# A change to a kernel

A Trainium2 kernel in raw Bass. Each change is traced through the code before it is run; then its result is given, and at the end why.

## The inputs

The reference program's inputs, by name, type and shape:

~~~text
x: float32 [8, 30, 30, 512]
L0_conv_w_q: float32 [512, 512]
L0_conv_b_q: float32 [512]
L0_conv_w_k: float32 [512, 512]
L0_conv_b_k: float32 [512]
L0_conv_w_v: float32 [512, 512]
L0_conv_b_v: float32 [512]
L0_conv_w_o: float32 [512, 512]
L0_conv_b_o: float32 [512]
L0_conv_dist_bias: float32 [60, 8]
L0_conv_dir_bias: float32 [16, 8]
L0_conv_ln1_g: float32 [512]
L0_conv_ln1_b: float32 [512]
L0_conv_w1: float32 [512, 2048]
L0_conv_b1: float32 [2048]
L0_conv_w2: float32 [2048, 512]
L0_conv_b2: float32 [512]
L0_conv_ln2_g: float32 [512]
L0_conv_ln2_b: float32 [512]
~~~

## The kernel

This version passes the check below. Parts that the changes do not touch are left out, as marked.

~~~python
from contextlib import ExitStack
import concourse.bass as bass
from concourse import mybir
F32 = mybir.dt.float32
F32R = mybir.dt.float32r
I32 = mybir.dt.int32
ALU = mybir.AluOpType
ACT = mybir.ActivationFunctionType
P = 128
IMAGES, GRID, D = 8, 30, 512
S = GRID * GRID
NH = 8
DK = D // NH
FF = 2048
KC = D // P
PAIRS = NH // 2
# ... lines 17 to 19 left out
ROWS = 4
TILE = ROWS * GRID
TILES = -(-GRID // ROWS)
LAST = S - (TILES - 1) * TILE
SPAD = TILES * TILE
HALF = S // 2
SHIFTS = GRID + ROWS * (TILES - 1) + 2
UROWS, UCOLS = SHIFTS + ROWS - 1, 2 * GRID - 1
WINDOW = SHIFTS * GRID
# ... lines 29 to 35 stand in the diff
        def sem(name):
            return ctx.enter_context(nc.semaphore(name))
        CH = 413
        NCH = UROWS * UCOLS // CH
        assert NCH * CH == UROWS * UCOLS
# ... lines 41 to 58 stand in the diff
            def _(sp):
# ... lines 60 to 89 stand in the diff
                    dve.wait_ge(u_ready, j + 1)
                    nc.vector.tensor_copy(u_sb[:, j * CH:(j + 1) * CH], u_ps[0:NH, j % 4, 0:CH]).then_inc(u_copied, 1)
                n = 0
                for i in range(2):
# ... lines 94 to 104 stand in the diff
                for j in range(NCH):
                    if j >= 4:
# ... lines 107 to 113 stand in the diff
        def ps(name):
# ... lines 115 to 155 stand in the diff
        turned = sem("turned")
# ... lines 157 to 181 stand in the diff
                for counted in from_one:
                    sp.sem_inc(counted, 1)
# ... lines 184 to 295 stand in the diff
                            if t == 0 and c is not None:
                                stage(b, 0, c)
                            if t == 0 and h:
# ... lines 299 to 321 stand in the diff
                    top = (SHIFTS - ROWS + 1 - ROWS * t) * GRID + GRID - 1
                    nc.vector.tensor_tensor_reduce(s1[0:TILE, :, 0:HALF], s1[0:TILE, :, 0:HALF], window(h, TILE, top),
                                                   1.0, -3e38, ALU.add, ALU.max, maxima[:, t:t + 1]).then_inc(maxed, 1)
                def spread_max(b, h):
                    dve.wait_ge(turned, b * NH + (h + 1))
                    a = s1[0:TILES, 0:1, 0:TILE].to_broadcast([TILES, TILES, TILE])
# ... lines 328 to 343 stand in the diff
                            first_max(b, 0, i)
# ... lines 345 to 353 stand in the diff
                                first_max(b, h + 1, before)
                            add_bias(b, h, t)
# ... lines 356 to 387 stand in the diff
                    mm.then_inc(v_ready, 1)
                    for i in between[1:]:
                        first_scores(b, 0, i)
                def first_scores(b, h, t):
# ... lines 392 to 398 stand in the diff
                        pe.wait_ge(maxed, b * STEPS + (TILES * h + t))
                    for n in range(2):
                        mm = nc.tensor.matmul(s1[0:TILE, n, 0:HALF], q_hi2[0:DK, s, t * TILE:(t + 1) * TILE],
                                              k_hilo[0:DK, s, n * HALF:(n + 1) * HALF], start=True, stop=True)
                    mm.then_inc(first_ready, 1)
                def turn_max(b, h):
                    pe.wait_ge(maxed, b * STEPS + TILES * (h + 1))
                    nc.tensor.matmul(s1[0:TILES, 0, 0:TILE], maxima[:, :], ident[:, :], start=True, stop=True)\
                      .then_inc(turned, 1)
                def scores(b, h, t):
                    s, m, i = h % 2, tile_rows(t), TILES * h + t
                    if t == 0:
                        pe.wait_ge(lo_split, b * NH + (h + 2))
                        pe.wait_ge(max_spread, b * NH + (h + 2))
# ... lines 413 to 419 stand in the diff
                                         start=True, stop=False)
                    for n in range(2):
                        q = slice(n * HALF, (n + 1) * HALF)
                        mm = nc.tensor.matmul(st[i % 2][0:m, n, 0:HALF], k_hi1[:, s, t * TILE:t * TILE + m], q_lom[:, s, q],
                                              start=False, stop=True)
# ... lines 425 to 444 stand in the diff
                        if t == TURN_V:
                            turn_max(b, 0)
# ... lines 447 to 453 stand in the diff
                                turn_max(b, h + 1)
                            if before is not N:
                                first_scores(b, h + 1, before)
# ... lines 457 to 462 left out
                            for u in range(2 if t == TILES - 1 else 1 if t and len(late) > PV_LAG else 0):
                                weigh_values(b, *late.pop(0), h + 1, between if not u else N)
                            if t == 1 and c is not None:
# ... lines 466 to 471 stand in the diff
TT = SUB * SUBS
NT = TOKENS // TT
NEWTON = 3
RSQRT_MAGIC = 0x5F3759DF
def feed_forward(nc, dram):
    with ExitStack() as ctx:
        def sb(name, shape, dt=F32):
            return ctx.enter_context(nc.sbuf_tensor(name, shape, dt))
        def ps(name, shape):
            return ctx.enter_context(nc.psum_tensor(name, shape, F32))
        def sem(name):
            return ctx.enter_context(nc.semaphore(name))
# ... lines 484 to 490 left out
        ident = sb("ident2", [SUB, SUB])
# ... lines 492 to 506 left out
        sums = sb("sums_sb", [P, NH * TOKENS // P])
# ... lines 508 to 523 left out
        x_landed = [sem("x_landed_even"), sem("x_landed_odd")]
# ... lines 525 to 559 left out
        with nc.Block() as block:
            @block.sync
            def _(sp):
                def load_context(t, c):
# ... lines 564 to 566 left out
                    sp.sem_inc(sp_passed, 1)
# ... lines 568 to 573 left out
                def load_x(t, u, e):
                    sp.wait_ge(out_stored[e], u * 16)
                    sp.dma_start(res[:, e], dram["x"][bass.ds(t * TT, TT), :].rearrange("(s p) n -> p s n", p=SUB))\
                      .then_inc(x_landed[e], 16)
                def load_weights(n):
                    name, to, begin, end = weights[n]
                    with sp.Fori(begin, end) as k:
                        sp.dma_start(to[1][:, bass.ds(k, 1)].rearrange("p a n -> p (a n)").bitcast(F32),
                                     dram[name][bass.ds(k * P, P), :]).then_inc(weights_landed[n], 16)
                def front(t, u, e):
                    sp.dma_start(sums[:, :], dram["sums"].rearrange("h (a n) -> (h a) n", a=P // NH)).then_inc(sums_landed, 16)
                    load_weights(0)
                    for row, name in ((bo_row, "b_o"), (g1_row, "ln1_g"), (be1_row, "ln1_b"), (g2_row, "ln2_g"),
                                      (be2_row, "ln2_b"), (b2_row, "b2")):
                        sp.dma_start(row[:, :], dram[name].to_broadcast([SUB, D])).then_inc(rows_landed, 16)
                    for col, name in ((b1_col, "b1"), (g1_col, "ln1_g_col"), (be1_col, "ln1_b_col")):
                        sp.dma_start(col[:, :], dram[name]).then_inc(rows_landed, 16)
# ... lines 591 to 619 left out
            def _(pool):
# ... lines 621 to 648 left out
                def first(t, u, e):
                    nc.gpsimd.memset(ident[:, :], 0.0).then_inc(ident_set, 1)
                    pool.wait_ge(ident_set, 1)
                    nc.gpsimd.affine_select(out=ident[:, :], in_=ident[:, :], compare_op=ALU.not_equal, fill=1.0,
                                            base=0, pattern=[[-1, SUB]], channel_multiplier=1).then_inc(ident_set, 1)
# ... lines 654 to 713 left out
            def _(dve):
# ... lines 715 to 748 left out
                def h_lower(t, f):
                    dve.wait_ge(h_hi, t * FC + (f + 1))
                    nc.vector.tensor_tensor(h_t[1][:, f % 2], g[:, f % 2], h_t[0][:, f % 2].bitcast(F32),
                                            ALU.subtract).then_inc(h_split, 1)
# ... lines 753 to 757 left out
                def weights_lower(n):
                    dve.wait_ge(weights_hi, n + 1)
                    _, to, begin, end = weights[n]
                    nc.vector.tensor_tensor(to[1][:, begin:end], to[1][:, begin:end].bitcast(F32),
                                            to[0][:, begin:end].bitcast(F32), ALU.subtract).then_inc(weights_lo, 1)
                def front(t, u, e):
                    dve.wait_ge(sums_landed, 16)
                    nc.vector.reciprocal(sums[:, :], sums[:, :]).then_inc(inverted, 1)
# ... lines 766 to 807 left out
            def _(pe):
                PASSES = ((0, 0), (0, 1), (1, 0))
                def project_out(t, e, s):
# ... lines 811 to 813 left out
                    for k in range(KC):
                        for x, w in PASSES:
                            mm = nc.tensor.matmul(z_ps[0:SUB, s, :], parts_t[e][x][:, k, s * SUB:(s + 1) * SUB], wo[w][:, k, :],
                                                  start=(k + x + w == 0), stop=(k == KC - 1 and x == 1))
                    mm.then_inc(z_ready, 1)
                def turn(t, e, c):
# ... lines 820 to 823 left out
                    for s in range(SUBS):
                        mm = nc.tensor.transpose(z_ps[:, c % SUBS, s * SUB:(s + 1) * SUB], res[:, e, s, c * P:(c + 1) * P],
                                                 ident[:, :])
                    mm.then_inc(turned, 1)
                def widen(t, e, f):
# ... lines 829 to 831 left out
                    for k in range(KC):
                        for x, w in ((0, 0), (1, 0), (0, 1)):
                            mm = nc.tensor.matmul(h_ps[:, f % 2, 0:TT], w1[w][:, k, f * P:(f + 1) * P], parts_t[e][x][:, k, :],
                                                  start=(k + x + w == 0), stop=(k == KC - 1 and w == 1))
                    mm.then_inc(h_ready, 1)
                def narrow(t, f, first_tile):
# ... lines 838 to 842 left out
                    for s in range(SUBS):
                        for x, w in PASSES:
                            mm = nc.tensor.matmul(y_ps[0:SUB, s, :], h_t[x][:, f % 2, s * SUB:(s + 1) * SUB], w2[w][:, f, :],
                                                  start=(f + x + w == 0), stop=(f == FC - 1 and x == 1))
                    mm.then_inc(y_step, 1)
# ... lines 848 to 854 left out
                def body(t, u, e, has_prev, has_next):
                    for f in range(FC):
# ... lines 857 to 863 left out
                        if OUT_AT <= f < OUT_AT + SUBS and has_next:
                            project_out(t + 1, 1 - e, f - OUT_AT)
                    narrow(t, FC - 1, not has_prev)
# ... lines 867 to 877 stand in the diff
    r, c = np.indices((UROWS, UCOLS))
    dh = (GRID + 1 - r).astype(np.float64)
    dw = (GRID - 1 - c).astype(np.float64)
# ... lines 881 to 887 left out
def kernel(**inputs):
# ... lines 889 to 904 left out
        arrays[name + "_col"] = columns(name)
    nc = bacc.Bacc("TRN2", target_bir_lowering=False, num_devices=1)
# ... lines 907 to 912 stand in the diff
    build(nc, dram)
    got = run_bass_kernel_spmd(nc, [arrays], core_ids=[0])
    return got.results[0]["out"].reshape(IMAGES, GRID, GRID, D)
~~~

## The check

Each version is built for the chip and then run in the instruction-level simulator with its race detector on. The run must end, and the outputs must be finite and agree with the reference within bounds. A version can fail by a data race, a semaphore race, a deadlock, NaN or inf, wrong values, a read of memory that it has not written, or a refusal by the build. The simulator fills memory that was never written with NaN and refuses most reads of bytes that still belong to an earlier tile.

## Change 1, to the kernel above

~~~diff
--- before.py
+++ after.py
@@ -29,7 +29,7 @@
 SCALE = DK ** -0.5
 def tile_rows(t):
     return TILE if t < TILES - 1 else LAST
-def prepare_tables(nc, dram, bias, wv_hi, wv_lo):
+def prepare(nc, dram, x_hi, x_lo, v_hi, k_hi1, q_hi2, ident, spread):
     with ExitStack() as ctx:
         def sb(name, shape, dt=F32):
             return ctx.enter_context(nc.sbuf_tensor(name, shape, dt))
@@ -41,18 +41,20 @@
         table = sb("table", [DISTS + DIRS, NH])
         onehot = sb("onehot", [DISTS + DIRS, UROWS * UCOLS])
         u_sb = sb("u_sb", [NH, UROWS * UCOLS])
-        raw = sb("raw", [P, 3, KC, D])
         qk_split = sb("qk_split", [P, PAIRS, 2, 2, KC, P], F32R)
+        wv_split = sb("wv_split", [P, 2, KC, D], F32R)
         u_ps = ctx.enter_context(nc.psum_tensor("u_ps", [P, 4, 512], F32))
         table_landed = sem("table_landed")
-        raw_landed = sem("raw_landed")
+        raw_landed = [sem("wq_landed"), sem("wk_landed"), sem("wv_landed")]
+        first_x_landed = sem("first_x_landed")
         u_ready = sem("u_ready")
         u_copied = sem("u_copied")
         skew_stored = sem("skew_stored")
-        bias_landed = sem("bias_landed")
+        x_hi_done = sem("first_x_hi")
         w_hi_done = sem("w_hi_done")
         w_lo_done = sem("w_lo_done")
-        qk_stored = sem("qk_stored")
+        split_stored = sem("split_stored")
+        constant_step = sem("constant_step")
         u_view = u_sb[:, :].rearrange("h (r c) -> h r c", c=UCOLS)
         with nc.Block() as block:
             @block.sync
@@ -60,30 +62,38 @@
                 sp.dma_start(table[0:DISTS, :], dram["dist_bias"]).then_inc(table_landed, 16)
                 sp.dma_start(table[DISTS:DISTS + DIRS, :], dram["dir_bias"]).then_inc(table_landed, 16)
                 sp.dma_start(onehot[:, :], dram["displacement_onehot"]).then_inc(table_landed, 16)
-                for i, name in enumerate(("w_q", "w_k", "w_v")):
-                    sp.dma_start(raw[:, i], dram[name].rearrange("(k p) n -> p k n", p=P)).then_inc(raw_landed, 16)
+                for i, name in enumerate(("w_q", "w_k")):
+                    for k in range(KC):
+                        sp.dma_start(qk_split[:, :, i, 1, k].bitcast(F32),
+                                     dram[name][k * P:(k + 1) * P, :].rearrange("p (c n) -> p c n", c=PAIRS))\
+                          .then_inc(raw_landed[i], 16)
+                sp.dma_start(wv_split[:, 1].bitcast(F32), dram["w_v"].rearrange("(k p) n -> p k n", p=P)).then_inc(raw_landed[2], 16)
+                with sp.Fori(0, KC) as k:
+                    sp.dma_start(x_lo[:, bass.ds(k, 1)].rearrange("p a n -> p (a n)").bitcast(F32),
+                                 dram["x_t"][bass.ds(k * P, P), 0:S]).then_inc(first_x_landed, 16)
                 sp.wait_ge(u_copied, NCH)
                 for w in range(GRID):
                     sp.dma_start(dram["skew"][:, w].rearrange("h (r c) -> h r c", c=GRID),
                                  u_view[:, :, GRID - 1 - w:2 * GRID - 1 - w]).then_inc(skew_stored, 16)
                 sp.wait_ge(skew_stored, 16 * GRID)
-                for a in range(ROWS):
-                    o = (ROWS - 1 - a) * GRID
-                    sp.dma_start(bias[a * GRID:(a + 1) * GRID, :, :],
-                                 dram["skew"][:, :, o:o + WINDOW].rearrange("h w n -> w h n")).then_inc(bias_landed, 16)
-                sp.wait_ge(bias_landed, 16 * ROWS)
             @block.scalar
             def _(act):
-                act.wait_ge(raw_landed, 48)
                 for i in range(2):
+                    act.wait_ge(raw_landed[i], 16 * KC)
                     for c in range(PAIRS):
-                        nc.scalar.activation(qk_split[:, c, i, 0], raw[:, i, :, c * P:(c + 1) * P],
+                        nc.scalar.activation(qk_split[:, c, i, 0], qk_split[:, c, i, 1].bitcast(F32),
                                              ACT.Copy).then_inc(w_hi_done, 1)
-                nc.scalar.activation(wv_hi[:, :, :], raw[:, 2], ACT.Copy).then_inc(w_hi_done, 1)
-                act.wait_ge(w_lo_done, 2 * PAIRS)
+                act.wait_ge(raw_landed[2], 16)
+                nc.scalar.activation(wv_split[:, 0], wv_split[:, 1].bitcast(F32), ACT.Copy).then_inc(w_hi_done, 1)
+                act.wait_ge(first_x_landed, 16 * KC)
+                for k in range(KC):
+                    nc.scalar.activation(x_hi[:, k], x_lo[:, k].bitcast(F32), ACT.Copy).then_inc(x_hi_done, 1)
+                act.wait_ge(w_lo_done, 2 * PAIRS + 1)
                 act.dma_start(dram["qk_weights"].rearrange("c p n -> p c n"),
-                              qk_split[:, :, :, :, :, :].rearrange("p c i s k n -> p c (i s k n)").bitcast(F32)).then_inc(qk_stored, 16)
-                act.wait_ge(qk_stored, 16)
+                              qk_split[:, :, :, :, :, :].rearrange("p c i s k n -> p c (i s k n)").bitcast(F32)).then_inc(split_stored, 16)
+                act.dma_start(dram["v_weights"], wv_split[:, :, :, :].rearrange("p s k n -> p (s k n)").bitcast(F32))\
+                   .then_inc(split_stored, 16)
+                act.wait_ge(split_stored, 32)
             @block.vector
             def _(dve):
                 for j in range(NCH):
@@ -94,11 +104,32 @@
                     for c in range(PAIRS):
                         n += 1
                         dve.wait_ge(w_hi_done, n)
-                        nc.vector.tensor_tensor(qk_split[:, c, i, 1], raw[:, i, :, c * P:(c + 1) * P],
+                        nc.vector.tensor_tensor(qk_split[:, c, i, 1], qk_split[:, c, i, 1].bitcast(F32),
                                                 qk_split[:, c, i, 0].bitcast(F32), ALU.subtract).then_inc(w_lo_done, 1)
                 dve.wait_ge(w_hi_done, n + 1)
-                nc.vector.tensor_tensor(wv_lo[:, :, :], raw[:, 2], wv_hi[:, :, :].bitcast(F32),
+                nc.vector.tensor_tensor(wv_split[:, 1], wv_split[:, 1].bitcast(F32), wv_split[:, 0].bitcast(F32),
                                         ALU.subtract).then_inc(w_lo_done, 1)
+                for k in range(KC):
+                    dve.wait_ge(x_hi_done, k + 1)
+                    nc.vector.tensor_tensor(x_lo[:, k], x_lo[:, k].bitcast(F32), x_hi[:, k].bitcast(F32), ALU.subtract)
+            @block.gpsimd
+            def _(pool):
+                nc.gpsimd.memset(ident[:, :], 0.0).then_inc(constant_step, 1)
+                nc.gpsimd.memset(spread[:, :, :], -1.0).then_inc(constant_step, 1)
+                pool.wait_ge(constant_step, 2)
+                nc.gpsimd.affine_select(out=ident[:, :], in_=ident[:, :], compare_op=ALU.not_equal, fill=1.0,
+                                        base=0, pattern=[[-1, TILE]], channel_multiplier=1).then_inc(constant_step, 1)
+                flat = spread[:, :, :].rearrange("p a n -> p (a n)")
+                nc.gpsimd.affine_select(out=flat, in_=flat, compare_op=ALU.is_ge, fill=0.0, base=0,
+                                        pattern=[[1, SPAD]], channel_multiplier=-TILE).then_inc(constant_step, 1)
+                pool.wait_ge(constant_step, 4)
+                nc.gpsimd.affine_select(out=flat, in_=flat, compare_op=ALU.is_ge, fill=0.0, base=TILE - 1,
+                                        pattern=[[-1, SPAD]], channel_multiplier=TILE)
+                for t in range(TILES):
+                    nc.gpsimd.memset(v_hi[:, t, :, DK:DK + 1].bitcast(F32), 1.0)
+                nc.gpsimd.memset(q_hi2[:, :, S:SPAD].bitcast(F32), 0.0).then_inc(constant_step, 1)
+                pool.wait_ge(constant_step, 5)
+                nc.gpsimd.memset(k_hi1[DK:DK + TILES, :, :].bitcast(F32), 1.0)
             @block.tensor
             def _(pe):
                 pe.wait_ge(table_landed, 48)
@@ -107,7 +138,7 @@
                         pe.wait_ge(u_copied, j - 3)
                     nc.tensor.matmul(u_ps[0:NH, j % 4, 0:CH], table[:, :], onehot[:, j * CH:(j + 1) * CH],
                                      start=True, stop=True).then_inc(u_ready, 1)
-def attention(nc, dram, bias, wv_hi, wv_lo, images):
+def attention(nc, dram, images, x_hi, x_lo, v_hi, k_hi1, q_hi2, ident, spread):
     with ExitStack() as ctx:
         def sb(name, shape, dt=F32):
             return ctx.enter_context(nc.sbuf_tensor(name, shape, dt))
@@ -115,41 +146,40 @@
             return ctx.enter_context(nc.psum_tensor(name, [P, 2, 512], F32))
         def sem(name):
             return ctx.enter_context(nc.semaphore(name))
-        x_raw = sb("x_raw", [P, 2, S])
-        x_hi = sb("x_hi", [P, KC, S], F32R)
-        x_lo = sb("x_lo", [P, KC, S], F32R)
+        bias = sb("bias", [TILE, NH, WINDOW])
         w_qk = sb("w_qk", [P, 2, 2, KC, P], F32R)
-        v = sb("v", [TILE, TILES, PAIRS, 3, DK])
+        v_lo = sb("v_lo", [TILE, TILES, D], F32R)
         probs = sb("probs", [TILE, 3, S])
-        q_f = sb("q_f", [P, 2, S])
-        k_f = sb("k_f", [P, 2, S])
-        q_hi2 = sb("q_hi2", [P, 2, SPAD], F32R)
+        p_parts = sb("p_parts", [P, 6, S], F32R)
+        wv = p_parts[:, :, :].rearrange("p a n -> p (a n)")[:, 0:2 * KC * D]
+        q_f = sb("q_f", [P, S])
+        k_f = sb("k_f", [P, S])
         k_hilo = sb("k_hilo", [P, 2, S], F32R)
-        k_hi1 = sb("k_hi1", [DK + TILES, 2, S], F32R)
         q_lom = sb("q_lom", [DK + TILES, 2, SPAD], F32R)
-        ctx_sb = sb("ctx_sb", [P, 2, S])
+        ctx_sb = sb("ctx_sb", [DK + 1, S])
         maxima = sb("maxima", [TILE, TILES])
         b_qk = sb("b_qk", [P, 2, PAIRS])
         bv = sb("bv", [TILE, D])
-        ident = sb("ident", [TILE, TILE])
-        spread = sb("spread", [TILES, TILES, TILE])
         st = [ps("st0"), ps("st1")]
         s1 = ps("s1")
         ct = ps("ct")
-        x_landed = [sem("x_landed0"), sem("x_landed1")]
+        x_landed = sem("x_landed")
+        x_upper_done = sem("x_upper_done")
         x_split = sem("x_split")
         wqk_landed = sem("wqk_landed")
+        wv_landed = sem("wv_landed")
         small_landed = sem("small_landed")
-        constants_set = sem("constants_set")
+        bias_landed = sem("bias_landed")
         qk_ready = sem("qk_ready")
         qk_staged = sem("qk_staged")
         head_hi = sem("head_hi")
         hi_copied = sem("hi_copied")
+        q_lo_done = sem("q_lo_done")
         lo_split = sem("lo_split")
-        pool_step = sem("pool_step")
-        pool_passed = sem("pool_passed")
         v_ready = sem("v_ready")
         v_staged = sem("v_staged")
+        v_upper_done = sem("v_upper_done")
+        v_split = sem("v_split")
         first_ready = sem("first_ready")
         first_seen = sem("first_seen")
         maxed = sem("maxed")
@@ -157,25 +187,46 @@
         max_spread = sem("max_spread")
         scores_ready = sem("scores_ready")
         biased = sem("biased")
+        p_upper_done = sem("p_upper_done")
         exped = sem("exped")
+        split_by_pool = sem("split_by_pool")
+        split_by_dve = sem("split_by_dve")
         pv_done = sem("pv_done")
         ctx_copied = sem("ctx_copied")
-        ctx_stored = [sem("ctx_stored0"), sem("ctx_stored1")]
+        ctx_stored = sem("ctx_stored")
         STEPS = NH * TILES
         N = None
-        FIRST = {True: [(N, N, N), (N, N, N), (N, 0, N), (1, N, N), (2, N, 3), (4, N, 5), (6, N, 7), (N, N, N)],
+        FIRST = {True: [(N, N, N), (N, N, N), (N, N, N), (N, 0, 1), (2, N, 3), (4, N, 5), (6, N, 7), (N, N, N)],
                  False: [(N, N, N), (N, 0, N), (1, N, N), (2, N, 3), (4, N, N), (5, N, 6), (7, N, N), (N, N, N)]}
         FIRST_V = [[], [], [0, 1], [2, 3], [4, 5], [6, 7], [], []]
         TURN_V = 6
         PV_LAG = 2
+        DVE_TILES = (1, 4)
+        QK_LOWER_AT = 3
         def halves(a):
             return a.rearrange("p (t n) -> p t n", t=2)
         def window(h, rows, top):
             stop = top - S
             return halves(bias[0:rows, h, top:(stop if stop >= 0 else None):-1])
-        def stages_pair(h):
-            return h // 2 + 1 if h % 2 == 0 and h // 2 + 1 < PAIRS else None
-        from_one = [x_split, qk_ready, v_ready, lo_split, max_spread, scores_ready, biased, pv_done, ctx_copied, *ctx_stored]
+        def pair_after(h):
+            return (h + 1) // 2 if h % 2 and h + 1 < NH else None
+        def wait_split(eng, b, s):
+            t = s % TILES
+            mine = [u for u in range(TILES) if (u in DVE_TILES) == (t in DVE_TILES)]
+            count = s // TILES * len(mine) + mine.index(t) + 1
+            eng.wait_ge(split_by_dve if t in DVE_TILES else split_by_pool, b * (NH * len(mine)) + (count + 1))
+        def lower_probs(eng, ops, b, h, t):
+            s, m = TILES * h + t, tile_rows(t)
+            eng.wait_ge(exped, b * STEPS + (s + 1))
+            eng.wait_ge(pv_done, b * STEPS + (s - 1 if s >= 3 else 1))
+            ops.tensor_tensor(p_parts[0:m, 3 + s % 3], probs[0:m, s % 3], p_parts[0:m, s % 3].bitcast(F32), ALU.subtract)\
+               .then_inc(split_by_dve if t in DVE_TILES else split_by_pool, 1)
+        def each_image(eng, image):
+            with eng.Fori(0, images - 1) as b:
+                image(b, True)
+            image(images - 1, False)
+        from_one = [x_split, qk_ready, v_ready, lo_split, max_spread, scores_ready, biased, pv_done, ctx_copied,
+                    ctx_stored, split_by_dve, split_by_pool]
         with nc.Block() as block:
             @block.sync
             def _(sp):
@@ -184,112 +235,123 @@
         with nc.Block() as block:
             @block.sync
             def _(sp):
+                def load_pair(c):
+                    sp.dma_start(w_qk[:, :, :, :, :].rearrange("p i s k n -> p (i s k n)").bitcast(F32),
+                                 dram["qk_weights"][c]).then_inc(wqk_landed, 16)
+                def load_v_weights():
+                    sp.dma_start(wv.bitcast(F32), dram["v_weights"]).then_inc(wv_landed, 16)
                 sp.dma_start(b_qk[:, 0], dram["b_q"]).then_inc(small_landed, 16)
                 sp.dma_start(b_qk[:, 1], dram["b_k"]).then_inc(small_landed, 16)
                 sp.dma_start(bv[:, :], dram["b_v"].to_broadcast([TILE, D])).then_inc(small_landed, 16)
-                with sp.Fori(0, images) as b:
-                    for k in range(KC):
-                        if k >= 2:
-                            sp.wait_ge(x_split, b * KC + (k - 1 + 1))
-                        else:
-                            sp.wait_ge(x_split, b * KC + 1)
-                        sp.dma_start(x_raw[:, k % 2, :], dram["x_t"][k * P:(k + 1) * P, bass.ds(b * S, S)])\
-                          .then_inc(x_landed[k % 2], 16)
-                    for c in range(PAIRS):
+                with sp.Fori(0, 1):
+                    load_pair(0)
+                    load_v_weights()
+                for a in range(ROWS):
+                    o = (ROWS - 1 - a) * GRID
+                    sp.dma_start(bias[a * GRID:(a + 1) * GRID, :, :],
+                                 dram["skew"][:, :, o:o + WINDOW].rearrange("h w n -> w h n")).then_inc(bias_landed, 16)
+                def image(b, has_next):
+                    for c in range(1, PAIRS):
                         sp.wait_ge(qk_ready, b * (2 * PAIRS) + (2 * c + 1))
-                        sp.dma_start(w_qk[:, :, :, :, :].rearrange("p i s k n -> p (i s k n)").bitcast(F32),
-                                     dram["qk_weights"][c]).then_inc(wqk_landed, 16)
+                        load_pair(c)
+                    if has_next:
+                        sp.wait_ge(v_ready, b * TILES + (TILES + 1))
+                        sp.wait_ge(qk_ready, b * (2 * PAIRS) + (2 * PAIRS + 1))
+                        load_pair(0)
+                        with sp.Fori(0, KC) as k:
+                            sp.dma_start(x_lo[:, bass.ds(k, 1)].rearrange("p a n -> p (a n)").bitcast(F32),
+                                         dram["x_t"][bass.ds(k * P, P), bass.ds(b * S + S, S)]).then_inc(x_landed, 16)
+                        sp.wait_ge(pv_done, b * STEPS + (STEPS + 1))
+                        load_v_weights()
+                each_image(sp, image)
             @block.gpsimd
             def _(pool):
-                nc.gpsimd.memset(ident[:, :], 0.0).then_inc(pool_step, 1)
-                nc.gpsimd.memset(spread[:, :, :], -1.0).then_inc(pool_step, 1)
-                pool.wait_ge(pool_step, 2)
-                nc.gpsimd.affine_select(out=ident[:, :], in_=ident[:, :], compare_op=ALU.not_equal, fill=1.0,
-                                        base=0, pattern=[[-1, TILE]], channel_multiplier=1).then_inc(pool_step, 1)
-                flat = spread[:, :, :].rearrange("p a n -> p (a n)")
-                nc.gpsimd.affine_select(out=flat, in_=flat, compare_op=ALU.is_ge, fill=0.0, base=0,
-                                        pattern=[[1, SPAD]], channel_multiplier=-TILE).then_inc(pool_step, 1)
-                pool.wait_ge(pool_step, 4)
-                nc.gpsimd.affine_select(out=flat, in_=flat, compare_op=ALU.is_ge, fill=0.0, base=TILE - 1,
-                                        pattern=[[-1, SPAD]], channel_multiplier=TILE).then_inc(pool_step, 1)
-                for t in range(TILES):
-                    nc.gpsimd.memset(v[:, t, :, 1, :], 1.0).then_inc(pool_step, 1)
-                pool.wait_ge(pool_step, 5 + TILES)
-                nc.gpsimd.memset(q_hi2[:, :, S:SPAD].bitcast(F32), 0.0).then_inc(pool_step, 1)
-                pool.wait_ge(pool_step, 6 + TILES)
-                nc.gpsimd.memset(k_hi1[DK:DK + TILES, :, :].bitcast(F32), 1.0).then_inc(pool_step, 1)
-                pool.wait_ge(pool_step, 7 + TILES)
-                nc.gpsimd.engine_nop().then_inc(constants_set, 1)
-                base = 7 + TILES
-                per = KC + NH
-                with pool.Fori(0, images) as b:
-                    pool.wait_ge(qk_ready, b * (2 * PAIRS) + 1)
-                    pool.wait_ge(v_ready, b * TILES + 1)
-                    for k in range(KC):
-                        pool.wait_ge(x_landed[k % 2], (b * (KC // 2) + (k // 2 + 1)) * 16)
-                        pool.sem_inc(pool_passed, 1)
-                        nc.gpsimd.tensor_copy(x_hi[:, k], x_raw[:, k % 2]).then_inc(pool_step, 1)
-                        pool.wait_ge(pool_step, b * per + (base + k + 1))
-                        nc.gpsimd.tensor_tensor(x_lo[:, k], x_raw[:, k % 2], x_hi[:, k].bitcast(F32),
-                                                ALU.subtract).then_inc(x_split, 1)
-                        pool.wait_ge(x_split, b * KC + (k + 2))
+                def lower_qk(b, h):
+                    s, r = h % 2, DK * (h % 2)
+                    pool.wait_ge(hi_copied, b * NH + (h + 1))
+                    nc.gpsimd.tensor_tensor(q_lom[0:DK, s, 0:S], q_f[r:r + DK], q_hi2[r:r + DK, s, 0:S].bitcast(F32),
+                                            ALU.subtract).then_inc(q_lo_done, 1)
+                    pool.wait_ge(q_lo_done, b * NH + (h + 1))
+                    nc.gpsimd.tensor_tensor(k_hilo[DK:P, s], k_f[r:r + DK], k_hilo[r:r + DK, s].bitcast(F32),
+                                            ALU.subtract).then_inc(lo_split, 1)
+                    pool.wait_ge(lo_split, b * NH + (h + 2))
+                def lower_x(b, k):
+                    pool.wait_ge(x_upper_done, b * KC + (k + 1))
+                    nc.gpsimd.tensor_tensor(x_lo[:, k], x_lo[:, k].bitcast(F32), x_hi[:, k].bitcast(F32),
+                                            ALU.subtract).then_inc(x_split, 1)
+                    pool.wait_ge(x_split, b * KC + (k + 2))
+                def image(b, has_next):
+                    lower_qk(b, 0)
                     for h in range(NH):
-                        s, j, r = h % 2, (h // 2) % 2, DK * (h % 2)
-                        pool.wait_ge(hi_copied, b * NH + (h + 1))
-                        nc.gpsimd.tensor_tensor(q_lom[0:DK, s, 0:S], q_f[r:r + DK, j], q_hi2[r:r + DK, s, 0:S].bitcast(F32),
-                                                ALU.subtract).then_inc(pool_step, 1)
-                        pool.wait_ge(pool_step, b * per + (base + KC + h + 1))
-                        nc.gpsimd.tensor_tensor(k_hilo[DK:P, s], k_f[r:r + DK, j], k_hilo[r:r + DK, s].bitcast(F32),
-                                                ALU.subtract).then_inc(lo_split, 1)
-                        pool.wait_ge(lo_split, b * NH + (h + 2))
+                        for t in range(TILES):
+                            if t not in DVE_TILES:
+                                lower_probs(pool, nc.gpsimd, b, h, t)
+                                wait_split(pool, b, TILES * h + t)
+                            if t == QK_LOWER_AT and h + 1 < NH:
+                                lower_qk(b, h + 1)
+                            if has_next and h == NH - 1 and t < KC:
+                                lower_x(b, t)
+                each_image(pool, image)
             @block.scalar
             def _(act):
                 def stage(b, i, c):
                     act.wait_ge(qk_ready, b * (2 * PAIRS) + (2 * c + i + 2))
-                    act.wait_ge(lo_split, b * NH + (1 + (2 * (c - 1) if c >= 2 else 0)))
-                    out = halves(q_f[:, c % 2, S - 1::-1]) if i == 0 else halves(k_f[:, c % 2, :])
-                    nc.scalar.activation(out, s1[:, :, 0:HALF], ACT.Identity, bias=b_qk[:, i, c:c + 1],
+                    act.wait_ge(lo_split, b * NH + (2 * c + 1))
+                    src = st[0] if c == 0 and i == 1 else s1
+                    out = halves(q_f[:, S - 1::-1]) if i == 0 else halves(k_f[:, :])
+                    nc.scalar.activation(out, src[:, :, 0:HALF], ACT.Identity, bias=b_qk[:, i, c:c + 1],
                                          scale=SCALE if i == 0 else 1.0).then_inc(qk_staged, 1)
                 def upper(b, h, part):
-                    s, j, r = h % 2, (h // 2) % 2, DK * (h % 2)
+                    s, r = h % 2, DK * (h % 2)
                     if part == 0:
                         act.wait_ge(qk_staged, b * (2 * PAIRS) + (2 * (h // 2) + 2))
                         act.wait_ge(scores_ready, b * STEPS + (1 + (TILES * (h - 1) if h else 0)))
-                        nc.scalar.activation(q_hi2[0:DK, s, 0:S], q_f[r:r + DK, j], ACT.Copy)
-                        nc.scalar.activation(k_hilo[0:DK, s], k_f[r:r + DK, j], ACT.Copy).then_inc(head_hi, 1)
+                        nc.scalar.activation(q_hi2[0:DK, s, 0:S], q_f[r:r + DK], ACT.Copy)
+                        nc.scalar.activation(k_hilo[0:DK, s], k_f[r:r + DK], ACT.Copy).then_inc(head_hi, 1)
                     else:
-                        nc.scalar.activation(q_hi2[DK:P, s, 0:S], q_f[r:r + DK, j], ACT.Copy)
+                        nc.scalar.activation(q_hi2[DK:P, s, 0:S], q_f[r:r + DK], ACT.Copy)
                         if r:
-                            nc.scalar.activation(k_hilo[DK:P, s], k_f[r:r + DK, j], ACT.Copy)
-                        nc.scalar.activation(k_hi1[0:DK, s], k_f[r:r + DK, j], ACT.Copy).then_inc(hi_copied, 1)
+                            nc.scalar.activation(k_hilo[DK:P, s], k_f[r:r + DK], ACT.Copy)
+                        nc.scalar.activation(k_hi1[0:DK, s], k_f[r:r + DK], ACT.Copy).then_inc(hi_copied, 1)
+                def upper_v(b, t):
+                    act.wait_ge(v_staged, b * TILES + (t + 1))
+                    m = tile_rows(t)
+                    nc.scalar.activation(v_hi[0:m, t, :, 0:DK], probs[0:m, t % 3, 0:D].rearrange("p (h n) -> p h n", n=DK),
+                                         ACT.Copy).then_inc(v_upper_done, 1)
+                def upper_x(b, k):
+                    act.wait_ge(x_landed, b * (KC * 16) + KC * 16)
+                    nc.scalar.activation(x_hi[:, k], x_lo[:, k].bitcast(F32), ACT.Copy).then_inc(x_upper_done, 1)
                 def exponentials(b, h, t):
-                    act.wait_ge(biased, b * STEPS + (TILES * h + t + 2))
-                    a = probs[0:tile_rows(t), (TILES * h + t) % 3, :]
+                    s, m = TILES * h + t, tile_rows(t)
+                    act.wait_ge(biased, b * STEPS + (s + 2))
+                    if s < 3:
+                        act.wait_ge(v_ready, b * TILES + (TILES + 1))
+                    else:
+                        act.wait_ge(pv_done, b * STEPS + (s - 1))
+                    a = probs[0:m, s % 3]
+                    nc.scalar.activation(p_parts[0:m, s % 3], a, ACT.Exp).then_inc(p_upper_done, 1)
                     nc.scalar.activation(a, a, ACT.Exp).then_inc(exped, 1)
                 def take_context(b, h):
                     act.wait_ge(pv_done, b * STEPS + (TILES * (h + 1) + 1))
-                    act.wait_ge(ctx_stored[h % 2], b * (PAIRS * 32) + (h // 2 * 32 + 1))
-                    nc.scalar.activation(halves(ctx_sb[:, h % 2, S - 1::-1]), ct[:, :, 0:HALF],
-                                         ACT.Copy).then_inc(ctx_copied, 1)
+                    act.wait_ge(ctx_stored, b * (NH * 32) + (h * 32 + 1))
+                    nc.scalar.activation(halves(ctx_sb[:, S - 1::-1]), ct[0:DK + 1, :, 0:HALF], ACT.Copy).then_inc(ctx_copied, 1)
                 def store_context(b, h):
-                    r = DK * (h % 2)
                     act.wait_ge(ctx_copied, b * NH + (h + 2))
-                    act.dma_start(dram["ctx"][h * DK:(h + 1) * DK, bass.ds(b * S, S)], ctx_sb[r:r + DK, h % 2, :])\
-                       .then_inc(ctx_stored[h % 2], 16)
-                    act.dma_start(dram["sums"][h:h + 1, bass.ds(b * S, S)], ctx_sb[DK - r:DK - r + 1, h % 2, :])\
-                       .then_inc(ctx_stored[h % 2], 16)
-                act.wait_ge(constants_set, 1)
+                    act.dma_start(dram["ctx"][h * DK:(h + 1) * DK, bass.ds(b * S, S)], ctx_sb[0:DK, :]).then_inc(ctx_stored, 16)
+                    act.dma_start(dram["sums"][h:h + 1, bass.ds(b * S, S)], ctx_sb[DK:DK + 1, :]).then_inc(ctx_stored, 16)
                 act.wait_ge(small_landed, 48)
                 nc.scalar.mul(b_qk[:, 0], b_qk[:, 0], SCALE).then_inc(small_landed, 1)
                 act.wait_ge(small_landed, 49)
-                with act.Fori(0, images) as b:
+                def image(b, has_next):
                     stage(b, 0, 0)
                     stage(b, 1, 0)
                     upper(b, 0, 0)
                     upper(b, 0, 1)
+                    for t in range(TILES):
+                        upper_v(b, t)
                     for h in range(NH):
-                        c = stages_pair(h)
-                        if h + 1 < NH:
+                        c = pair_after(h)
+                        if h + 1 < NH and c is None:
                             upper(b, h + 1, 0)
                         for t in range(TILES):
                             exponentials(b, h, t)
@@ -299,23 +361,32 @@
                                 take_context(b, h - 1)
                             if t == 1 and c is not None:
                                 stage(b, 1, c)
+                                upper(b, h + 1, 0)
                             if t == 1 and h:
                                 store_context(b, h - 1)
                             if t == 2 and h + 1 < NH:
                                 upper(b, h + 1, 1)
+                            if has_next and h == NH - 2 and 3 <= t < 3 + KC:
+                                upper_x(b, t - 3)
                     take_context(b, NH - 1)
                     store_context(b, NH - 1)
-                for stored in ctx_stored:
-                    act.wait_ge(stored, images * PAIRS * 32 + 1)
+                each_image(act, image)
+                act.wait_ge(ctx_stored, images * NH * 32 + 1)
             @block.vector
             def _(dve):
                 def take_v(b, t):
                     dve.wait_ge(v_ready, b * TILES + (t + 2))
+                    if t >= 3:
+                        dve.wait_ge(v_split, b * TILES + (t - 2))
                     m = tile_rows(t)
-                    src = st[t // 2 % 2][0:m, t % 2, :].rearrange("p (c e n) -> p c e n", e=2, n=DK)
-                    nc.vector.tensor_tensor(v[0:m, t, :, 0:3:2, :], src,
-                                            bv[0:m, :].rearrange("p (c e n) -> p c e n", e=2, n=DK),
+                    nc.vector.tensor_tensor(probs[0:m, t % 3, 0:D], st[(t // 2 + 1) % 2][0:m, t % 2, :], bv[0:m, :],
                                             ALU.add).then_inc(v_staged, 1)
+                def lower_v(b, t):
+                    dve.wait_ge(v_upper_done, b * TILES + (t + 1))
+                    m = tile_rows(t)
+                    nc.vector.tensor_tensor(v_lo[0:m, t].rearrange("p (h n) -> p h n", n=DK),
+                                            probs[0:m, t % 3, 0:D].rearrange("p (h n) -> p h n", n=DK),
+                                            v_hi[0:m, t, :, 0:DK].bitcast(F32), ALU.subtract).then_inc(v_split, 1)
                 def first_max(b, h, t):
                     dve.wait_ge(first_ready, b * STEPS + (TILES * h + t + 1))
                     dve.sem_inc(first_seen, 1)
@@ -328,16 +399,18 @@
                     nc.vector.tensor_tensor(q_lom[DK:DK + TILES, h % 2, :].rearrange("p (a n) -> p a n", a=TILES),
                                             a, spread[:, :, :], ALU.mult).then_inc(max_spread, 1)
                 def add_bias(b, h, t):
-                    s = TILES * h + t
+                    s, m = TILES * h + t, tile_rows(t)
                     dve.wait_ge(scores_ready, b * STEPS + (s + 2))
-                    dve.wait_ge(pv_done, b * STEPS + (1 + (s - 2 if s >= 3 else 0)))
-                    m = tile_rows(t)
+                    if s >= 3:
+                        wait_split(dve, b, s - 3)
+                    elif s == 0:
+                        dve.wait_ge(v_split, b * TILES + TILES)
                     top = ROWS * (TILES - 1 - t) * GRID + S - 1
                     nc.vector.tensor_tensor(halves(probs[0:m, s % 3, :]), st[s % 2][0:m, :, 0:HALF], window(h, m, top),
                                             ALU.add).then_inc(biased, 1)
-                dve.wait_ge(constants_set, 1)
                 dve.wait_ge(small_landed, 48)
-                with dve.Fori(0, images) as b:
+                dve.wait_ge(bias_landed, 16 * ROWS)
+                def image(b, has_next):
                     dve.wait_ge(pv_done, b * STEPS + 1)
                     for t in range(TILES):
                         for i in FIRST_V[t]:
@@ -345,9 +418,12 @@
                         if t == TURN_V:
                             spread_max(b, 0)
                         take_v(b, t)
+                        if t:
+                            lower_v(b, t - 1)
+                    lower_v(b, TILES - 1)
                     for h in range(NH):
                         for t in range(TILES):
-                            before, after, between = FIRST[stages_pair(h) is not None][t] if h + 1 < NH else (N, N, N)
+                            before, after, between = FIRST[pair_after(h) is not None][t] if h + 1 < NH else (N, N, N)
                             if t == TILES - 1 and h + 1 < NH:
                                 spread_max(b, h + 1)
                             if before is not N:
@@ -356,32 +432,44 @@
                             for i in (after, between):
                                 if i is not N:
                                     first_max(b, h + 1, i)
+                            if t - 1 in DVE_TILES:
+                                lower_probs(dve, nc.vector, b, h, t - 1)
+                each_image(dve, image)
             @block.tensor
             def _(pe):
                 def project(b, i, c):
+                    out = s1
                     if i == 0:
                         pe.wait_ge(wqk_landed, (b * PAIRS + (c + 1)) * 16)
-                        pe.wait_ge(max_spread, b * NH + (1 + (2 * c - 1 if c else 0)))
+                        pe.wait_ge(max_spread, b * NH + (2 * c + 1))
+                    elif c == 0:
+                        out = st[0]
+                        pe.wait_ge(biased, b * STEPS + 1)
                     else:
                         pe.wait_ge(qk_staged, b * (2 * PAIRS) + (2 * c + 1))
                     for k in range(KC):
                         for w, xs in ((0, x_hi), (0, x_lo), (1, x_hi)):
                             for n in range(2):
-                                mm = nc.tensor.matmul(s1[:, n, 0:HALF], w_qk[:, i, w, k, :],
+                                mm = nc.tensor.matmul(out[:, n, 0:HALF], w_qk[:, i, w, k, :],
                                                       xs[:, k, n * HALF:(n + 1) * HALF],
                                                       start=(k == 0 and w == 0 and xs is x_hi),
                                                       stop=(k == KC - 1 and w == 1))
                     mm.then_inc(qk_ready, 1)
                 def project_v(b, t, between):
                     m = tile_rows(t)
+                    if t == 0:
+                        pe.wait_ge(wv_landed, b * 16 + 16)
+                    if t == 2:
+                        pe.wait_ge(qk_staged, b * (2 * PAIRS) + 2)
                     if t < 4:
                         pe.wait_ge(biased, b * STEPS + 1)
                     else:
                         pe.wait_ge(v_staged, b * TILES + (t - 3))
                     for k in range(KC):
-                        for xs, w in ((x_hi, wv_hi), (x_hi, wv_lo), (x_lo, wv_hi)):
-                            mm = nc.tensor.matmul(st[t // 2 % 2][0:m, t % 2, :], xs[:, k, t * TILE:t * TILE + m], w[:, k, :],
-                                                  start=(k == 0 and xs is x_hi and w is wv_hi),
+                        for xs, w in ((x_hi, 0), (x_hi, 1), (x_lo, 0)):
+                            at = (w * KC + k) * D
+                            mm = nc.tensor.matmul(st[(t // 2 + 1) % 2][0:m, t % 2, :], xs[:, k, t * TILE:t * TILE + m], wv[:, at:at + D],
+                                                  start=(k == 0 and xs is x_hi and w == 0),
                                                   stop=(k == KC - 1 and xs is x_lo))
                         if k == KC // 2 - 1 and between:
                             first_scores(b, 0, between[0])
@@ -392,7 +480,7 @@
                     s = h % 2
                     if t == 0:
                         pe.wait_ge(head_hi, b * NH + (h + 1))
-                        pe.wait_ge(qk_staged, b * (2 * PAIRS) + 2 * min(PAIRS, (h + 1) // 2 + 1 if h else 1))
+                        pe.wait_ge(qk_staged, b * (2 * PAIRS) + 2 * (h // 2 + 1))
                         if h:
                             pe.wait_ge(max_spread, b * NH + (h + 1))
                     else:
@@ -413,7 +501,7 @@
                     if i < 2:
                         pe.wait_ge(v_staged, b * TILES + TILES)
                     else:
-                        pe.wait_ge(biased, b * STEPS + (i - 1 + 1))
+                        pe.wait_ge(biased, b * STEPS + i)
                     for n in range(2):
                         q = slice(n * HALF, (n + 1) * HALF)
                         nc.tensor.matmul(st[i % 2][0:m, n, 0:HALF], k_hilo[:, s, t * TILE:t * TILE + m], q_hi2[:, s, q],
@@ -425,20 +513,26 @@
                     mm.then_inc(scores_ready, 1)
                 def weigh_values(b, h, t, h_next=None, between=None):
                     m, i = tile_rows(t), TILES * h + t
-                    pe.wait_ge(exped, b * STEPS + (i + 1))
+                    pe.wait_ge(p_upper_done, b * STEPS + (i + 1))
                     if t == 0:
                         pe.wait_ge(ctx_copied, b * NH + (h + 1))
-                    e = h % 2
-                    vs = v[0:m, t, h // 2, e:e + 2, :].rearrange("p a n -> p (a n)")
+                        if h == 0:
+                            pe.wait_ge(v_split, b * TILES + TILES)
                     for n in range(2):
-                        mm = nc.tensor.matmul(ct[:, n, 0:HALF], vs, probs[0:m, i % 3, n * HALF:(n + 1) * HALF],
-                                              start=(t == 0), stop=(t == TILES - 1))
-                        if n == 0 and between is not N:
-                            first_scores(b, h_next, between)
+                        nc.tensor.matmul(ct[0:DK + 1, n, 0:HALF], v_hi[0:m, t, h], p_parts[0:m, i % 3, n * HALF:(n + 1) * HALF],
+                                         start=(t == 0), stop=False)
+                    for n in range(2):
+                        nc.tensor.matmul(ct[0:DK, n, 0:HALF], v_lo[0:m, t, h * DK:(h + 1) * DK],
+                                         p_parts[0:m, i % 3, n * HALF:(n + 1) * HALF], start=False, stop=False)
+                    if between is not N:
+                        first_scores(b, h_next, between)
+                    wait_split(pe, b, i)
+                    for n in range(2):
+                        mm = nc.tensor.matmul(ct[0:DK + 1, n, 0:HALF], v_hi[0:m, t, h], p_parts[0:m, 3 + i % 3, n * HALF:(n + 1) * HALF],
+                                              start=False, stop=(t == TILES - 1))
                     mm.then_inc(pv_done, 1)
-                pe.wait_ge(constants_set, 1)
-                with pe.Fori(0, images) as b:
-                    pe.wait_ge(x_split, b * KC + (KC + 1))
+                def image(b, has_next):
+                    pe.wait_ge(x_split, b * KC + 1)
                     project(b, 0, 0)
                     project(b, 1, 0)
                     for t in range(TILES):
@@ -447,7 +541,7 @@
                         project_v(b, t, FIRST_V[t])
                     late = []
                     for h in range(NH):
-                        c = stages_pair(h)
+                        c = pair_after(h)
                         for t in range(TILES):
                             before, after, between = FIRST[c is not None][t] if h + 1 < NH else (N, N, N)
                             if t == TILES - 1 and h + 1 < NH:
@@ -466,6 +560,7 @@
                                 project(b, 1, c)
                     for at in late:
                         weigh_values(b, *at)
+                each_image(pe, image)
 TOKENS = IMAGES * S
 SUB = 120
 SUBS = 3
@@ -867,11 +962,19 @@
                 tiles(pe, front, body, nothing)
 def build(nc, dram, images=IMAGES):
     with ExitStack() as ctx:
-        bias = ctx.enter_context(nc.sbuf_tensor("bias", [TILE, NH, WINDOW], F32))
-        wv_hi = ctx.enter_context(nc.sbuf_tensor("wv_hi", [P, KC, D], F32R))
-        wv_lo = ctx.enter_context(nc.sbuf_tensor("wv_lo", [P, KC, D], F32R))
-        prepare_tables(nc, dram, bias, wv_hi, wv_lo)
-        attention(nc, dram, bias, wv_hi, wv_lo, images)
+        def sb(name, shape, dt=F32):
+            return ctx.enter_context(nc.sbuf_tensor(name, shape, dt))
+        kept = {
+            "x_hi": sb("x_hi", [P, KC, S], F32R),
+            "x_lo": sb("x_lo", [P, KC, S], F32R),
+            "v_hi": sb("v_hi", [TILE, TILES, NH, DK + 1], F32R),
+            "k_hi1": sb("k_hi1", [DK + TILES, 2, S], F32R),
+            "q_hi2": sb("q_hi2", [P, 2, SPAD], F32R),
+            "ident": sb("ident", [TILE, TILE]),
+            "spread": sb("spread", [TILES, TILES, TILE]),
+        }
+        prepare(nc, dram, **kept)
+        attention(nc, dram, images, **kept)
     feed_forward(nc, dram)
 def displacement_onehot():
     import numpy as np
@@ -907,6 +1010,7 @@
     dram = {name: nc.dram_tensor(name, a.shape, mybir.dt.from_np(a.dtype), kind="ExternalInput").ap()
             for name, a in arrays.items()}
     for name, shape in (("skew", (NH, GRID, UROWS * GRID)), ("qk_weights", (PAIRS, P, 4 * KC * P)),
+                        ("v_weights", (P, 2 * KC * D)),
                         ("ctx", (D, TOKENS)), ("sums", (NH, TOKENS)), ("inverse", (NH, TOKENS))):
         dram[name] = nc.dram_tensor(name, shape, F32, kind="Internal").ap()
     dram["out"] = nc.dram_tensor("out", (TOKENS, D), F32, kind="ExternalOutput").ap()
~~~

### Trace

1. Hunks in order.
   - `prepare` replaces `prepare_tables`: `raw` goes, weights land in the low halves of `qk_split`/`wv_split`, and image 0 lands in `x_lo`. ACT/DVE split in place and Pool sets the constants. `bias` moves to `attention`.
   - `attention` buffers: new `p_parts`, `wv` aliasing it, `v_lo`, `v_hi`; single `q_f`, `k_f`, `ctx_sb`. New semaphores, some in `from_one`. `FIRST` shifts and `pair_after` replaces `stages_pair`.
   - SP: next image's x, pair 0 and V weights are prefetched. Pool: lowers q/k, probabilities, x.
   - ACT: `upper_v`, `upper_x`, two Exps. DVE: `lower_v`, some `lower_probs`.
   - PE: `project(b,1,0)` uses `st[0]`; V banks swap; `weigh_values` makes three passes into `ct`.
   - `build` holds the `kept` tensors; `v_weights` is a new DRAM tensor.

2. Space, bytes per partition. Kept: x 14400+14400, `v_hi` 16640, `k_hi1` 7200, `q_hi2` 7680, `ident` 480, `spread` 3840 = 64640. Attention: `bias` 57600, `w_qk` 8192, `v_lo` 16384, `probs` 10800, `p_parts` 21600, `q_f`+`k_f` 7200, `k_hilo` 7200, `q_lom` 7680, `ctx_sb` 3600, small 2112 = 142368. The total is 207008. The same count for the old version gives about 211344, and that built. Prepare is far smaller, and PSUM stays at 4 x 2 banks.

3. Prepare counts. `raw_landed[i]` gets 4 x 16 and ACT waits `16 * KC`; `first_x_landed` is likewise awaited in full. No partial sum is used, which matters because the Trainium skill says only the full DMA increment means the data landed. ACT writes half 0, and DVE overwrites half 1 after `w_hi_done`. The stores wait for `w_lo_done` 9 = 8 + 1. Both stores are awaited at 32 before the block ends.

4. Pool constants: two memsets give 2, two selects give 4, and the `q_hi2` memset gives 5. The third select and the `v_hi` memsets carry no increment. Is the lost `constants_set` harmful? All consumers stand in a later `nc.Block()`. The old version already let `wv_lo` cross that boundary with no wait on its last `w_lo_done`, so the boundary orders the DVE's x lowers too.

5. `wv` over `p_parts`: 2*4*512 = 4096 of 5400 elements. Could Exp for s=0 overwrite weights in use? `exponentials` for s<3 waits `v_ready` b*8+9, which from one means all eight V projections. `lower_probs` writes slots 3..5 only after `exped`, so it follows that wait. The reload waits `pv_done` b*64+65, i.e. all 64 steps. Each such step waited on its split and its Exp. The alias is closed.

6. Slot reuse for s>=3. Exp of s writes `p_parts[s%3]` with `pv_done` at s-1, i.e. s-2 finished steps, index up to s-3. For s=3 that is value 2, step 0 done. The lower slot uses the same count. `add_bias` reuses `probs[s%3]` after `wait_split(s-3)`. Pool tiles are 0,2,3,5,6,7: 6 per head, 48 per image; DVE has 2 and 16. At h=1,t=4: count 2+1+1 = 4, plus one. The counts match `from_one`.

7. V staging through `probs`: `take_v` t=3 waits `v_split` 1, i.e. `lower_v(0)`, issued after `take_v(1)`. `lower_v` itself waits `v_upper_done`, so ACT has read the slot. `add_bias` s=0 waits all eight splits. The last image's probabilities are gone by `pv_done`, waited first by DVE.

8. PSUM in an image head: `project(b,1,0)` fills `st[0]` after all old biases. V tiles 0,1 use `st[1]`; t=2 uses `st[0]` after `qk_staged` 2, so ACT has read it. t=4 returns to the bank of t=0 after `v_staged` 1, and t=6 to that of t=2 after 3. `first_scores` needs `s1`, free by the same `qk_staged`. For an odd head's pair, `project(b,0,c)` waits `max_spread` 2c+1, i.e. heads through 2c-1 = h spread. `project(b,1,c)` waits the staging of part 0.

9. Single `q_f`/`k_f`: `stage` waits `lo_split` 2c+1, so heads to 2c-1 are lowered. Each `lo_split` follows `q_lo_done`, covering both reads. Uppers for that older pair precede on ACT and fed `hi_copied`. No overwrite is seen.

10. Deadlock walk, lag 2 (the scores and append lines 457-462 are left out, so their order is inferred from the printed loop). PE weighs tile t-2 at trip t from t=2, two at t=7, and the leftover tile 7 at the next head's t=1. Exp at t needs tile t-3, weighed at trip t-1. DVE lowers tile 1 at t=2 and tile 4 at t=5, before PE weighs them at t=3 and t=6. `between` first scores are issued before `wait_split(pe, b, i)`. At t=6 in a True head, `first_scores` 7 needs `first_max` 6, done before DVE's `add_bias` 6. `take_context(h-1)` on ACT at t=0 needs tile 7 weighed at PE t=1, which needs Pool's lower of tile 7 and an Exp already issued. It does not need ACT's later work.

11. Does the True table start too early? `after`=0 at t=3 needs `head_hi` of h+1, made by ACT at t=1 after `stage(b,1,c)`, whose `project` is at PE t=1. Pool's `lower_qk(h+1)` at t=3 needs ACT's part 1 at t=2. In False heads `upper(h+1,0)` precedes Exp 0, in time for `after`=0 at t=1. No cycle.

12. x prefetch: SP waits `v_ready` +9 and `qk_ready` +9, so every reader of x in the image is done. ACT waits b*64+64 on `x_landed`, and Pool lowers after `x_upper_done`. PE in image 1 waits `x_split` 5 = 1+4. `wqk_landed` for image 1 is 80 = five loads, each issued after the former's use.

13. Accumulation: `start=(t == 0)` on `ct[0:65, n]` clears each bank once, over three quadrants per the Trainium skill. The later `ct[0:64]` and `ct[0:65]` passes add without start. Is row 64 the sum? Column DK of `v_hi` stays 1.0, since `upper_v` writes `0:DK` only. Passes over `p` high and low give the full sum; `v_lo` rightly adds nothing there. `ctx_copied` guards the next start. A 65-column F32R stationary operand is unusual; the Trainium skill states no even-count rule, so a small build risk stays.

14. Output: a single `ctx_sb` needs the earlier pair of stores, `ctx_stored` h*32+1, before `take_context`. The final wait is 8*8*32+1. Operands of each two-input DVE subtraction start in one quadrant, and Pool touches only SBUF.

15. Weighing: no fault was followed to an end. The riskiest new access is Exp into `p_parts` above the aliased V weights, closed by `act.wait_ge(v_ready, b * TILES + (TILES + 1))`, and the reload by SP's full `pv_done` wait. The remaining risks are the lag order in left-out lines and the 65-column operand. The forecast is a pass.

Verdict before the run: it passes the check (chance of passing: 80 in 100).

### Result

The version passed the check.

## Why change 1 passed

A near version failed with a data race:

~~~text
RaceCondition: Single-core race (core 0)
WRITE(probs) without proper synchronization with prior op READ(probs) which is DVE instruction #54, but this WRITE is only synchronized with DVE instructions through #53.
Prior Instruction I-2246 : DVE TensorTensor wait:S[v_upper_done]>=R[DVE_tmp_2224] out=[dt.float32r@v_lo_set+3072:[[4096, 120], [1, 512]]] in=[dt.float32@probs_set:[[2700, 120], [1, 512]], dt.float32@v_hi_set+3120:[[4160, 120], [65, 8], [1, 64]]] op=AluOpType.subtract  update:S[v_split]++1
[cut]
~~~

From that version to this one:

~~~diff
--- before.py
+++ after.py
@@ -404,4 +404,6 @@
                     if s >= 3:
                         wait_split(dve, b, s - 3)
+                    elif s == 0:
+                        dve.wait_ge(v_split, b * TILES + TILES)
                     top = ROWS * (TILES - 1 - t) * GRID + S - 1
                     nc.vector.tensor_tensor(halves(probs[0:m, s % 3, :]), st[s % 2][0:m, :, 0:HALF], window(h, m, top),
~~~

The easiest place to break was the reuse of `probs`. In this version it holds the V projection before it holds scores. `lower_v(b, 6)` reads `probs[0:m, t % 3, 0:D]`, slot 0. `add_bias(b, 0, 0)` then writes slot 0.

Both are on DVE, but the checker demands a semaphore chain even between these two instructions of one engine; the message alone does not show this, because its printed part names only the reader's engine, but the repair does, since its only change is a DVE wait in front of a DVE write.

The near version lacked `elif s == 0: dve.wait_ge(v_split, b * TILES + TILES)`. Its prior instruction writes `v_lo_set+3072`, which is 6*512, and reads `v_hi_set+3120`, which is 6*520, and `probs_set` at offset 0. So it is `lower_v(b, 6)`, DVE instruction #54. The printed part does not name the writer; the repair points to `add_bias` at s = 0, because the only line it adds is a wait there, before that function's write to slot 0.

DVE issues `take_v(b, 7)` just before `lower_v(b, 6)`. `scores` waits for `v_staged` 8, the increment of `take_v(b, 7)`, so `scores_ready` orders work likely through #53 and no further.

The added wait asks for eight `v_split` increments per image. It therefore also covers `lower_v(b, 7)` in slot 1 and `lower_v(b, 5)` in slot 2, before s = 1 and s = 2. From s = 3, `wait_split(dve, b, s - 3)` guards the slot. The chip was not run.

The trace in hindsight. Step 7 decided it: "`add_bias` s=0 waits all eight splits" is exactly the line whose absence raced in the near version. It named the wait without working out which reader it protects in each slot.

Recounts agree: 207008 bytes against 211344 before, split waits of 6 and 2 tiles per head, and 80 on `wqk_landed` in image 1.

Step 10 rested on left-out lines for the append order. The pass shows that no deadlock arose from it in the simulator. It also settles step 13's build doubt: the 65-column operand was accepted. Neither result speaks for the chip.

To carry over. When a change gives a staging buffer a second user on the same engine, check that a wait or an explicit drain orders the first write of the new use behind the last reads of the old use, for each slot. A wait that covers only the old use's writes leaves the reads unordered for this checker.
